# A change to a kernel

A Trainium2 kernel in Tile for eight cores. Each change is traced through the code before it is run; then its result is given, and at the end why.

## The inputs

From the reference program:

~~~python
kernel_name = 'mk_xattn_ffn_d1_seqx_r2_db2d44'
~~~

The reference program's inputs, by name, type and shape, before any split over the cores:

~~~text
x: bfloat16 [32, 512, 512]
ctx_1024: bfloat16 [32, 512, 512]
L0_xattn_Wq: bfloat16 [512, 512]
L0_xattn_bq: bfloat16 [512]
L0_xattn_Wk: bfloat16 [512, 512]
L0_xattn_bk: bfloat16 [512]
L0_xattn_Wv: bfloat16 [512, 512]
L0_xattn_bv: bfloat16 [512]
L0_ffn_gate_weight: bfloat16 [8, 512]
L0_ffn_ln_gamma: bfloat16 [512]
L0_ffn_ln_beta: bfloat16 [512]
L0_ffn_wi: bfloat16 [8, 512, 2048]
L0_ffn_wo: bfloat16 [8, 2048, 512]
L0_ffn_conf_w1: bfloat16 [256, 512]
L0_ffn_conf_b1: bfloat16 [256]
L0_ffn_conf_w2: bfloat16 [1, 256]
L0_ffn_conf_b2: bfloat16 [1]
L0_ffn_comp_w: bfloat16 [1, 512]
L0_ffn_comp_b: bfloat16 [1]
~~~

## The kernel

This version passes the check below. Parts that the changes do not touch are left out, as marked.

~~~python
import numpy as np
import ml_dtypes
import concourse.bass as bass
import concourse.tile as tile
from concourse import mybir
BF = mybir.dt.bfloat16
F32 = mybir.dt.float32
I32 = mybir.dt.int32
U32 = mybir.dt.uint32
U16 = mybir.dt.uint16
ALU = mybir.AluOpType
ACTF = mybir.ActivationFunctionType
AX = mybir.AxisListType
GROUPS = [list(range(8))]
S = 512
D = 512
NB = 4
RW = 516
EPS = 1e-5
OOB = 65535.0
def input_shard_spec():
    sh = ("core_a", "core_b", "hbm")
    return {
        "x": (sh, None, None),
        "ctx_1024": (sh, None, None),
    }
def _consts():
    lam = np.arange(S) / S
    alpha = float(np.clip(1.0 * (1.0 + 0.5 * (1.5 - 2.0) / 2.0), 0.1, 3.0))
    beta = 2 * 1 + 1 - 2 * 1.5
    wave = np.sin(alpha * lam) * np.cos(-2.0 * lam + beta * lam**2)
    sg = lambda z: 1.0 / (1.0 + np.exp(-z))
    b = lambda z: 0.9 * 0.5 + 0.1 * sg(z)
    ms = 0.4 * b(0.7) + 0.3 * b(0.8) + 0.3 * b(0.6)
    k = np.arange(S)
    kf = (k.astype(np.float32) + np.float32(1e-10)).astype(np.float64)
    G = np.exp(1j * 1.5 * np.arctan(np.log(kf))) ** 3
    Gs = (G + np.conj(G[(-k) % S])) / 2
    p = np.arange(128)
    tok = np.zeros((4, 128), np.int64)
    for h in range(2):
# ... lines 42 to 44 left out
    for l in range(2):
        n = p * 2 + l
        for par in range(2):
            ang = 2 * np.pi * np.outer(n, 2 * np.arange(128) + par) / S
            Fm[:, l, par, :128] = np.cos(ang)
            im = -np.sin(ang)
# ... lines 51 to 54 left out
    for fc in range(2):
        fr = 2 * np.arange(128) + fc
        for j in range(4):
            E = np.exp(2j * np.pi * np.outer(fr, tok[j]) / S) * (2.0 / S * Gs[fr])[:, None]
            if fc == 0:
                E[0] = 0
            E = E * (ms * ms * 0.5)
# ... lines 62 to 65 left out
    spec[0] = spec[2] = 1.0
    spec[1] = spec[3] = sgn.reshape(-1)
    wavef = (1 + 0.1 * wave)[tok].T
    return dict(F=Fm, Inv=Inv, spec=spec, wavef=wavef, ms=ms,
                gdc=float(Gs[0].real) / S, gny=float(Gs[256].real) / S, tok=tok)
def _bf(a):
    return np.ascontiguousarray(np.asarray(a, np.float64).astype(np.float32).astype(ml_dtypes.bfloat16))
def _f32(a):
    return np.ascontiguousarray(np.asarray(a, np.float32))
def kernel(tc: tile.TileContext, ins: dict, outs: list) -> None:
    nc = tc.nc
    C = _consts()
# ... lines 78 to 83 left out
    id_d = nc.inline_tensor(_bf(np.eye(128)), "cId")
    tri = np.zeros((128, 256))
    tri[:, :128] = np.triu(np.ones((128, 128)), 1)
    tri[:, 128:] = 1.0
    tri_d = nc.inline_tensor(_bf(tri), "cTri")
    io = np.tile(np.repeat(np.arange(128), 16), (128, 1))
    io_d = nc.inline_tensor(_bf(io), "cIota")
# ... lines 91 to 96 left out
                vals[r, :, 0, i * 4 + j] = (i * 4096 + r * 512 + n) // 128
                vals[r, :, 1, i * 4 + j] = n % 128 + 1
        rmask[r, 0, :r] = 1.0
        rmask[r, 0, 8:10] = (r, r + 8)
    vals_d = nc.inline_tensor(_bf(vals), "cVals")
    rmask_d = nc.inline_tensor(_f32(rmask), "cRmask")
    e8 = np.tile(np.concatenate([np.tri(8).reshape(-1), 8.0 - np.arange(8)]), (128, 1))
    e8_d = nc.inline_tensor(_f32(e8), "cE8")
    allg = nc.dram_tensor("allg", [NB * 8 * 512, RW], U16)
    from contextlib import ExitStack
    with ExitStack() as st:
        cp = st.enter_context(tc.sbuf_pool(name="cp", bufs=1))
        one = st.enter_context(tc.sbuf_pool(name="one", bufs=1))
# ... lines 110 to 113 left out
        def pxt(shape):
            t = px.tile([128, 512], F32, name="x1")
            n = int(np.prod(shape[1:]))
            return t[0:shape[0], 0:n]
        V, A, T, G, SY = nc.vector, nc.scalar, nc.tensor, nc.gpsimd, nc.sync
        pid = nc.sync.partition_id()
        def load(name, shape, dt, src):
            t = cp.tile(shape, dt, name=name)
            SY.dma_start(out=t[:], in_=src)
            return t
        xt_all, mt_all = [], [None] * NB
        for b in range(NB):
            xt_all.append(cp.tile([128, 4, 512], BF, name="xt%d" % b))
        def load_mt(eng, b):
            mt_all[b] = wk.tile([128, 4, 512], BF, name="mt", bufs=2)
            ld(eng, mt_all[b], "ctx_1024", b)
        def ld(eng, t, name, b):
            eng.dma_start(out=t[:].rearrange("p (h l) d -> p h (l d)", h=2), in_=ins[name][b].rearrange("(h p l) d -> p h (l d)", h=2, l=2))
        load_mt(SY, 0)
        ld(A, xt_all[0], "x", 0)
        Fc = load("Fc", [128, 2, 2, 256], BF, F_d[:, :, :, :])
        ident = load("ident", [128, 128], BF, id_d[:, :])
        Wr = [None] * 3
        for i, n in ((1, "k"), (0, "q"), (2, "v")):
            t = wk.tile([128, 4, 512], BF, name="E", bufs=3)
            (SY if n == "v" else A).dma_start(out=t[:], in_=ins["L0_xattn_W" + n].rearrange("(c p) i -> p c i", p=128))
            Wr[i] = t
        wav = load("wav", [128, 4], F32, wav_d[:, :])
        biasr = cp.tile([128, 3, 4], BF, name="biasr")
        for i, n in enumerate(("q", "k", "v")):
            SY.dma_start(out=biasr[:, i, :], in_=ins["L0_xattn_b" + n].rearrange("(c p) -> p c", p=128), allow_slow_non_contiguous=True)
        for b in range(1, NB):
            ld(SY, xt_all[b], "x", b)
            if b == 1:
                load_mt(SY, 1)
                Invc = load("Invc", [128, 4, 512], BF, Inv_d[:, :, :])
                specc = load("specc", [4, 512], BF, spec_d[:, :])
        tric = load("tric", [128, 256], BF, tri_d[:, :])
        gater = cp.tile([8, 512], BF, name="gater")
        SY.dma_start(out=gater[:], in_=ins["L0_ffn_gate_weight"][:, :])
        gbr = cp.tile([128, 2, 4], BF, name="gbr")
        SY.dma_start(out=gbr[:, 0, :], in_=ins["L0_ffn_ln_gamma"].rearrange("(c p) -> p c", p=128), allow_slow_non_contiguous=True)
        SY.dma_start(out=gbr[:, 1, :], in_=ins["L0_ffn_ln_beta"].rearrange("(c p) -> p c", p=128), allow_slow_non_contiguous=True)
        e8c = load("e8c", [128, 72], F32, e8_d[:, :])
        ioc = load("ioc", [128, 128, 16], BF, io_d[:, :].rearrange("p (k c) -> p k c", c=16))
        valc = load("valc", [128, 2, 16], BF, vals_d[bass.ds(pid, 1), :, :, :].rearrange("o p v c -> (o p) v c"))
        rmc = load("rmc", [1, 16], F32, rmask_d[bass.ds(pid, 1), :, :].rearrange("o p c -> (o p) c"))
        biasf = cp.tile([128, 3, 4], F32, name="biasf")
        gb = cp.tile([128, 2, 4], F32, name="gb")
        mhalf = cp.tile([128, 16], F32, name="mhalf")
        V.memset(mhalf[:], -0.5)
        mone = cp.tile([128, 16], F32, name="mone")
        V.memset(mone[:], -1.0)
        epst = cp.tile([128, 1], F32, name="epst")
        V.memset(epst[:], EPS)
        ones1 = cp.tile([1, 128], F32, name="ones1")
        V.memset(ones1[:], 1.0)
        def wtrans(i, cpy):
            wt = cp.tile([128, 4, 512], BF, name="WT%d" % i)
            for ic in range(4):
                ps = pm.tile([128, 512], F32, name="mm")
                pb = ps[:, 0:256].bitcast(BF)
                for oc in range(4):
                    T.transpose(pb[:, oc * 128:(oc + 1) * 128], Wr[i][:, oc, ic * 128:(ic + 1) * 128], ident[:])
                cpy(wt[:, ic, :], pb)
            return wt
        wi_t = [cp.tile([128, 4, 512], BF, name="wi%d" % k) for k in range(4)]
        wo_t = [cp.tile([128, 4, 512], BF, name="wo%d" % k) for k in range(4)]
        EX = cp.tile([128, 4, 4, 8], F32, name="EX")
        OH = cp.tile([128, 4, 4, 8], BF, name="OH")
        MV = cp.tile([128, 16, 2], F32, name="MV")
        SGm = cp.tile([128, 16], F32, name="SGm")
        NBm = cp.tile([128, 16], F32, name="NBm")
        qts = [None] * NB
        def xstats(b):
            bs = wk.tile([128, 4, 6], F32, name="bsx")
            for j in range(4):
                V.bn_stats(bs[:, j, :], xt_all[b][:, j, :])
            for j in range(4):
                V.bn_aggr(MV[:, b * 4 + j, :], bs[:, j, :])
        def xchain(eng, b0, b1):
# ... lines 195 to 197 left out
            def t(name):
                return one.tile([128, n], F32, name="%s_%d" % (name, b0))
            r, n2, om = t("xr"), t("xn"), t("xo")
            sg = SGm[:, sl]
            def p1():
                A.activation(r[:], var, ACTF.Sqrt, bias=epst[:, 0:1])
                A.activation(n2[:], var, ACTF.Sqrt, scale=512.0)
            def p2():
                if eng is V:
                    V.reciprocal(r[:], r[:])
                else:
                    G.tensor_tensor(r[:], r[:], mone[:, 0:n], ALU.pow)
                eng.tensor_tensor(n2[:], n2[:], r[:], ALU.mult)
            def p3():
                A.activation(om[:], n2[:], ACTF.Exp, scale=-1.0)
            def p4():
                eng.tensor_scalar(om[:], om[:], 1.0, None, ALU.add)
                if eng is V:
                    V.reciprocal(om[:], om[:])
                else:
                    G.tensor_tensor(om[:], om[:], mone[:, 0:n], ALU.pow)
                eng.tensor_scalar(sg, om[:], -3.9, None, ALU.mult)
                for _ in range(10):
                    if eng is V:
                        V.scalar_tensor_tensor(sg, sg, 3.9, sg, ALU.add, ALU.mult)
                    else:
                        G.tensor_scalar(om[:], sg, 3.9, None, ALU.add)
                        G.tensor_tensor(sg, sg, om[:], ALU.mult)
                eng.tensor_scalar(sg, sg, -0.1 / 3.9, 0.95, ALU.mult, ALU.add)
                sg3 = sg.rearrange("p (b j) -> p b j", j=4)
                eng.tensor_tensor(sg3, sg3, wav[:].unsqueeze(1).broadcast_to([128, b1 - b0, 4]), ALU.mult)
                eng.tensor_tensor(sg, sg, r[:], ALU.mult)
                eng.tensor_tensor(NBm[:, sl], mean, sg, ALU.mult)
                eng.tensor_scalar(NBm[:, sl], NBm[:, sl], -1.0, None, ALU.mult)
            return p1, p2, p3, p4
        def qapply(b, on_act):
            qt = wk.tile([128, 4, 512], BF, name="qt", bufs=2)
            for j in range(4):
                n = b * 4 + j
                if on_act:
                    A.activation(qt[:, j, :], xt_all[b][:, j, :], ACTF.Identity, bias=NBm[:, n:n + 1], scale=SGm[:, n:n + 1])
                else:
                    V.tensor_scalar(qt[:, j, :], xt_all[b][:, j, :], SGm[:, n:n + 1], NBm[:, n:n + 1], ALU.mult, ALU.add)
            qts[b] = qt
        def fold(src, tag):
            f = wk.tile([128, 4, 512], BF, name=tag)
            V.tensor_tensor(f[:, 0:2, :], src[:, 0:2, :], src[:, 2:4, :], ALU.add)
            V.tensor_tensor(f[:, 2:4, :], src[:, 0:2, :], src[:, 2:4, :], ALU.subtract)
            return f
        def dft(src, s, lo32):
            at = wk.tile([128, 4, 512], BF, name="at%d" % s)
            for c in range(4):
                ps = pm.tile([128, 512], F32, name="mm")
                pv = ps[:].rearrange("p (r f k) -> p r f k", r=2, f=2)
                for par in range(2):
                    for l in range(2):
                        T.matmul(pv[:, :, par, :], src[:, par * 2 + l, c * 128:(c + 1) * 128], Fc[:, l, par, :], start=(l == 0), stop=(l == 1))
                A.copy(at[:, c, :], ps[:])
                A.copy(lo32[:, s, c, :], ps[:, 0:512:256])
            return at
        def proj(o, src):
            E = wk.tile([128, 4, 2, 2, 128], BF, name="E", bufs=3)
            for ri in range(2):
                for fc in range(2):
                    ps = pm.tile([128, 512], F32, name="mm")
                    f0 = ri * 256 + fc * 128
                    for c in range(4):
                        T.matmul(ps[:], src[:, c, f0:f0 + 128], WT[o][:, c, :], start=(c == 0), stop=(c == 3))
                    A.copy(E[:, :, ri, fc, :], ps[:].rearrange("p (c k) -> p c k", c=4))
                    if ri:
                        A.mul(E[:, 2, ri, fc, :], ps[:, 256:384], -1.0)
            return E
        def combos(o, E, m=None):
            e = E[:].rearrange("p c r f k -> p c r (f k)")
            if m is None:
                m = wk.tile([128, 8, 256], BF, name="M%d" % o, bufs=1)
# ... lines 274 to 282 left out
        def spec_lo(lo32):
            lo = wk.tile([128, 2, 4, 4], BF, name="lo")
            V.tensor_copy(lo[:, :, :, 0:2], lo32[:])
            V.tensor_tensor(lo[:, :, :, 2:4], lo32[:], lo[:, :, :, 0:2], ALU.subtract)
            return lo
        def spec_proj(lo):
            spt = px.tile([128, 512], F32, name="x1")
            sp = spt[:, 0:48]
            for o in range(3):
                s = 1 if o == 0 else 0
                for c4 in range(4):
                    for c in range(4):
                        T.matmul(sp[:, (o * 4 + c4) * 4:(o * 4 + c4 + 1) * 4], WT[o][:, c, c4 * 128:(c4 + 1) * 128], lo[:, s, c, :], start=(c == 0), stop=(c == 3))
            spx = wk.tile([128, 3, 4, 4], F32, name="spx")
            A.copy(spx[:], sp.rearrange("p (o c k) -> p o c k", o=3, c=4))
            return spx
        def spec_ham(spx):
            spv = wk.tile([128, 3, 4, 2], F32, name="spv")
# ... lines 301 to 303 left out
            def ham(o, a, bb):
                t = wk.tile([128, 4, 4, 2], F32, name="hamt")
# ... lines 306 to 317 left out
            hq = wk.tile([128, 4, 2], F32, name="hq")
            ham(hq, spv[:, 0], spv[:, 1])
            hp = wk.tile([128, 4, 2], F32, name="hp")
# ... lines 321 to 323 left out
            hl = wk.tile([128, 4, 4], BF, name="hl")
            G.tensor_copy(hl[:, :, 0:2], hp[:])
            G.tensor_tensor(hl[:, :, 2:4], hp[:], hl[:, :, 0:2], ALU.subtract)
            return hl
        def matprod(a, bm, ops):
            t = wk.tile([128, 2, 2, 2, 1024], BF, name="T", bufs=1)
            c = wk.tile([128, 8, 256], BF, name="C", bufs=1)
# ... lines 331 to 335 left out
            def mul(p, l):
                V.tensor_tensor(t[:, p, l].rearrange("p i (q k) -> p i q k", q=4),
                                av[:, :, l, p, :].unsqueeze(2).broadcast_to([128, 2, 4, 256]),
                                bv[:, l].unsqueeze(1).broadcast_to([128, 2, 4, 256]), ALU.mult)
            for p in range(2):
                for l in range(2):
                    ops.append(lambda p=p, l=l: mul(p, l))
                ops.append(lambda p=p: V.tensor_tensor(u[:, p], tf[:, p, 0], tf[:, p, 1], ALU.add))
            ops.append(lambda: V.tensor_tensor(c[:, 0:8:2, :], uv[:, 0, :, 0], uv[:, 1, :, 1], ALU.subtract))
            ops.append(lambda: V.tensor_tensor(c[:, 1:8:2, :], uv[:, 0, :, 1], uv[:, 1, :, 0], ALU.add))
            return c
        def quat(c2):
            cv = c2[:].rearrange("p (e r) (f k) -> p e r f k", e=4, f=2)
            P = wk.tile([128, 2, 2, 4, 128], BF, name="P", bufs=1)
            V.tensor_tensor(P[:, :, :, 0, :], cv[:, 0], cv[:, 3], ALU.add)
            V.tensor_tensor(P[:, :, :, 3, :], cv[:, 2], cv[:, 1], ALU.subtract)
            V.tensor_tensor(P[:, 0, :, 1, :], cv[:, 0, 1], cv[:, 3, 1], ALU.subtract)
            V.tensor_tensor(P[:, 1, :, 1, :], cv[:, 3, 0], cv[:, 0, 0], ALU.subtract)
            V.tensor_tensor(P[:, 0, :, 2, :], cv[:, 1, 1], cv[:, 2, 1], ALU.add)
            V.scalar_tensor_tensor(P[:, 1, :, 2, :], cv[:, 1, 0], -1.0, cv[:, 2, 0], ALU.mult, ALU.subtract)
            return P
        def small(name):
            return wk.tile([128, 4], F32, name=name)
        def spec_rows(hl):
            spt = px.tile([128, 512], F32, name="x1")
            for c4 in range(4):
                T.matmul(spt[0:4, c4 * 128:(c4 + 1) * 128], hl[:, c4, :], ident[:], start=True, stop=True)
            spr = wk.tile([4, 512], BF, name="spr")
            A.copy(spr[:], spt[0:4, :])
            return spr
        def inverse(b, P, spr, hook=None):
            xps = []
            for j in range(4):
                if hook:
                    hook(j, xps)
                ps = px.tile([128, 512], F32, name="x1")
# ... lines 372 to 376 left out
            bs = wk.tile([128, 4, 6], F32, name="bsy")
            mv1 = wk.tile([128, 4, 2], F32, name="mvy")
            def stat(j):
                V.bn_stats(bs[:, j, :], xps[j][:])
                V.bn_aggr(mv1[:, j, :], bs[:, j, :])
            return xps, mv1, [lambda j=j: stat(j) for j in range(4)]
        def act_stats(xps, mv1):
            s12 = wk.tile([128, 2, 4], F32, name="s12")
            for j in range(4):
                jk = wk.tile([128, 512], BF, name="jk", bufs=1)
                A.activation(jk[:], xps[j][:], ACTF.Identity, accum_out=s12[:, 0, j:j + 1])
                A.activation(jk[:], xps[j][:], ACTF.Square, accum_out=s12[:, 1, j:j + 1])
            G.tensor_scalar(s12[:], s12[:], 1.0 / 512, None, ALU.mult)
            m2 = small("m2")
            G.tensor_tensor(m2[:], s12[:, 0, :], s12[:, 0, :], ALU.mult)
            G.tensor_tensor(m2[:], s12[:, 1, :], m2[:], ALU.subtract)
            G.tensor_scalar(mv1[:, :, 1], m2[:], 0.0, None, ALU.max)
            G.tensor_copy(mv1[:, :, 0], s12[:, 0, :])
        def ychain(mv1, eng):
            r1 = small("r1")
            eng.tensor_scalar(r1[:], mv1[:, :, 1], EPS, None, ALU.add)
            G.tensor_tensor(r1[:], r1[:], mhalf[:, 0:4], ALU.pow)
            onep = small("onep")
            eng.tensor_scalar(onep[:], r1[:], 1.0, None, ALU.add)
            nmr = small("nmr")
            eng.tensor_tensor(nmr[:], mv1[:, :, 0], r1[:], ALU.mult)
            eng.tensor_scalar(nmr[:], nmr[:], -1.0, None, ALU.mult)
            return r1, onep, nmr
        def ychain2(mv1, r1, onep, eng):
            r2 = small("r2")
            eng.tensor_tensor(r2[:], r1[:], r1[:], ALU.mult)
            eng.tensor_tensor(r2[:], r2[:], mv1[:, :, 1], ALU.mult)
            eng.tensor_scalar(r2[:], r2[:], EPS, None, ALU.add)
            G.tensor_tensor(r2[:], r2[:], mhalf[:, 0:4], ALU.pow)
            eng.tensor_tensor(r2[:], r2[:], r1[:], ALU.mult)
            ab = wk.tile([128, 2, 4], F32, name="ab", bufs=3)
            if True:
# ... lines 414 to 418 left out
        def put_ab(ab, rowu, eng):
            return eng.tensor_copy(rowu[:, :, 512:516].bitcast(F32).rearrange("p j k -> p k j"), ab[:])
        def base_rows(xps, onep, nmr):
            rowu = wk.tile([128, 4, RW], U16, name="row")
            row = rowu[:].bitcast(BF)
            def do(js):
                for j in js:
                    A.activation(row[:, j, 0:512], xps[j][:], ACTF.Identity, bias=nmr[:, j:j + 1], scale=onep[:, j:j + 1])
            return rowu, row, do
        def send_rows(b, rowu, first=None):
            agc = allg[b * 4096:(b + 1) * 4096, :].rearrange("(r n) w -> r n w", r=8)
            with tc.collective(replica_groups=GROUPS, shared_outs=[agc], sems=1, stream="rows%d" % (b % 2)) as cc:
                if first:
                    first()
                inc = cc.remote_dma_broadcast_einops(
                    allg[b * 4096:(b + 1) * 4096, :].rearrange("(r h p l) w -> r p h (l w)", r=8, h=2, l=2),
                    rowu[:].rearrange("p (h l) w -> p h (l w)", h=2),
                    remote_sem=cc.sems[0], repeat="R p h f -> S R p h f")
                cc.wait_inc(cc.sems[0], inc, acquire=[agc])
        def copy_out(b, r0=0, r1=8):
            agc = allg[b * 4096:(b + 1) * 4096, :].rearrange("(r n) w -> r n w", r=8)
            return SY.dma_start(out=out.rearrange("(r i n) d -> i r n d", r=8, i=4)[b, r0:r1], in_=agc[r0:r1, :, 0:512].bitcast(BF), cond=(pid == 0))
        def gate_t(row, tail=False):
            bTs = []
            for j in range(4):
                ps = (pm.tile([128, 512], F32, name="mm") if tail else px.tile([128, 512], F32, name="x1"))[:, 0:256].bitcast(BF)
                for c in range(4):
                    T.transpose(ps[:, c * 128:(c + 1) * 128], row[:, j, c * 128:(c + 1) * 128], ident[:])
                bT = wk.tile([128, 512], BF, name="bT", bufs=4)
                A.copy(bT[:], ps)
                bTs.append(bT)
            return bTs
        def gating(bTs):
            zp = px.tile([128, 512], F32, name="x1")
            for j in range(4):
                for c in range(4):
                    T.matmul(zp[:, j * 16:(j + 1) * 16], bTs[j][:, c * 128:(c + 1) * 128], gG[:, c, :], start=(c == 0), stop=(c == 3))
            zs = wk.tile([128, 4, 16], F32, name="zs")
            A.copy(zs[:], zp[:, 0:64].rearrange("p (j k) -> p j k", j=4))
            return zs
        def choose(b, zs, ab, exps=None):
            lg = wk.tile([128, 4, 8], F32, name="lg", bufs=4)
            bc = lambda ap: ap.unsqueeze(2).broadcast_to([128, 4, 8])
            bc1 = lambda ap: ap.unsqueeze(1).broadcast_to([128, 4, 8])
            V.tensor_tensor(lg[:], zs[:, :, 0:8], zs[:, :, 8:16], ALU.add)
            V.tensor_tensor(lg[:], lg[:], bc(ab[:, 0, :]), ALU.mult)
            t2 = wk.tile([128, 4, 8], F32, name="t2")
# ... lines 466 to 469 left out
            V.reduce_max(mx[:], lg[:], AX.X)
            V.tensor_tensor(lg[:], lg[:], bc(mx[:]), ALU.subtract)
            ex = lambda: A.activation(EX[:, b], lg[:], ACTF.Exp)
            ex() if exps is None else exps.append(ex)
            V.tensor_scalar(t2[:], lg[:], 0.0, None, ALU.is_equal)
            V.tensor_tensor(t2[:], t2[:], bc1(e8c[:, 64:72]), ALU.mult)
            V.reduce_max(mx[:], t2[:], AX.X)
            V.tensor_tensor(OH[:, b], t2[:], bc(mx[:]), ALU.is_equal)
        def lo_tile():
            return wk.tile([128, 2, 4, 2], F32, name="lo32")
        def after(i, j, why):
            tc.add_manual_dep(i.ins, j.ins.name, mybir.DependencyInfo(mybir.DependencyClass.Sync, mybir.DependencyReason.DATA), reason=why)
        def wload(tiles, name, reg, eng=SY, **kw):
            out_ = []
            for k in range(4):
                if name == "L0_ffn_wi":
                    src = ins[name][bass.ds(reg, 1), :, k * 512:(k + 1) * 512]
                else:
                    src = ins[name][bass.ds(reg, 1), k * 512:(k + 1) * 512, :]
                out_.append(eng.dma_start(out=tiles[k][:], in_=src.rearrange("o (c p) i -> (o p) c i", p=128), **kw))
            return out_
        zt = cp.tile([128, 512], BF, name="zt")
        V.memset(zt[:], 0.0)
        dum = cp.tile([128, 1], F32, name="dum")
        with tc.manual_schedule(engines={mybir.EngineType.PE, mybir.EngineType.Activation, mybir.EngineType.DVE, mybir.EngineType.Pool}):
# ... lines 495 to 498 left out
            WT = [None] * 3
            mf = fold(mt_all[0], "mtf")
            xstats(0)
            lo32 = lo_tile()
            c0 = xchain(V, 0, 1)
            atm = dft(mf, 0, lo32)
            c0[0]()
            c0[1]()
            c0[2]()
            WT[1] = wtrans(1, V.tensor_copy)
            Ek = proj(1, atm)
            c0[3]()
            qapply(0, False)
            qf = fold(qts[0], "qtf")
            WT[0] = wtrans(0, A.copy)
            combos_k = combos(1, Ek)
            xstats(1)
            c1 = xchain(V, 1, 2)
            atq = dft(qf, 1, lo32)
            c1[0]()
            c1[1]()
            c1[2]()
            Eq = proj(0, atq)
            mf = fold(mt_all[1], "mtf")
            lo = spec_lo(lo32)
            c1[3]()
            WT[2] = wtrans(2, A.copy)
            Ev = proj(2, atm)
            combos_v = wk.tile([128, 8, 256], BF, name="M2", bufs=1)
# ... lines 528 to 530 left out
            for b in range(NB):
                last = b + 1 == NB
                if b + 2 < NB:
                    load_mt(SY, b + 2)
                if b > 1:
                    copy_out(b - 2, 0, 5) if b > 2 else None
                if pend:
                    spx = spec_proj(lo)
# ... lines 539 to 542 left out
                if pend:
                    xps, mv1, st_ops = inverse(b - 1, *pend)
                    act_stats(xps, mv1)
                    r1, onep, nmr = ychain(mv1, G)
                    rowu, row, base = base_rows(xps, onep, nmr)
                combos_q = combos(0, Eq)
# ... lines 549 to 552 left out
                for i in range(n1):
                    ops[i]()
                    if b == 0 and i in (3, 5):
                        xstats(2 if i == 3 else 3)
                if b == 0:
                    combos(2, Ev, combos_v)
# ... lines 559 to 569 left out
                    def late():
                        abs_.append(ychain2(mv1, r1, onep, G))
                        abs_.append(put_ab(abs_[0], rowu, G))
# ... lines 573 to 578 left out
                if last:
                    A.activation(dum[:], epst[:], ACTF.Sqrt)
                    warm = pm.tile([128, 512], F32, name="mm")
                    for _ in range(26):
                        T.matmul(warm[:], zt[:, 0:128], zt[:], start=True, stop=True)
                if not last:
                    if b == 0:
                        gG = cp.tile([128, 4, 16], BF, name="gG")
                        ST = cp.tile([128, 16], F32, name="ST")
                        ps = px.tile([128, 512], F32, name="x1")[:, 0:256].bitcast(BF)
                        for c in range(4):
                            T.transpose(ps[:, c * 128:c * 128 + 8], gater[:, c * 128:(c + 1) * 128], ident[0:8, 0:8])
                        gT = cp.tile([128, 4, 8], F32, name="gT")
                        A.copy(gT[:], ps.rearrange("p (c k) -> p c k", c=4)[:, :, 0:8])
                        gf = cp.tile([128, 2, 4, 8], F32, name="gf")
                        for w in range(2):
                            G.tensor_tensor(gf[:, w], gT[:], gb[:, w, :].unsqueeze(2).broadcast_to([128, 4, 8]), ALU.mult)
                        ghl = cp.tile([128, 2, 2, 4, 8], BF, name="ghl")
# ... lines 597 to 613 left out
                P = quat(c2_)
# ... lines 615 to 619 left out
                if b == 1:
                    zs = gating(bTs)
                    choose(0, zs, ab, exps)
                    pef = one.tile([1, 9], F32, name="pef")
                    V.tensor_tensor(pef[:, 0:8], OH[0:1, 0, 0, :], e8c[0:1, 64:72], ALU.mult)
                    V.reduce_sum(pef[:, 8:9], pef[:, 0:8], AX.X)
                    pei = one.tile([1, 1], I32, name="pei")
                    V.tensor_scalar(pei[:], pef[:, 8:9], -1.0, 8.0, ALU.mult, ALU.add)
                    hv_ = one.tile([1, 2], F32, name="hv_")
# ... lines 629 to 631 left out
                    cnt = one.tile([1, 16], F32, name="cnt")
# ... lines 633 to 667 left out
            yb = wk.tile([128, 4, 512], BF, name="qt", bufs=2)
            bTs = []
            def turn(j, xps):
                ps = pm.tile([128, 512], F32, name="mm")[:, 0:256].bitcast(BF)
                for c in range(4):
                    T.transpose(ps[:, c * 128:(c + 1) * 128], yb[:, j, c * 128:(c + 1) * 128], ident[:])
                bT = wk.tile([128, 512], BF, name="bT", bufs=4)
                A.copy(bT[:], ps)
                bTs.append(bT)
            zsps = []
            row = rowu[:].bitcast(BF)
            def hook(j, xps):
                if j == 1:
                    zsps.append(gate_t(row, True))
                if j == 2:
                    zsps.append(gating(zsps[0]))
                if j:
                    A.copy(yb[:, j - 1, :], xps[j - 1][:])
                if j > 1:
                    turn(j - 2, xps)
# ... lines 688 to 706 left out
            aby, ab = wk.tile([128, 2, 4], F32, name="aby"), wk.tile([128, 2, 4], F32, name="abz")
# ... lines 708 to 716 left out
            def late_ab():
                V.reciprocal(ab[:, 1, :], onep[:])
                V.tensor_tensor(ab[:, 0, :], aby[:, 0, :], ab[:, 1, :], ALU.mult)
                V.scalar_tensor_tensor(ab[:, 1, :], mv1[:, :, 0], -1.0, ab[:, 0, :], ALU.mult, ALU.mult)
                put_ab(ab, rowu, V)
            SG = one.tile([128, 8, 8], BF, name="SG")
# ... lines 723 to 729 left out
            cntall = one.tile([1, 8, 16], F32, name="cntall")
# ... lines 731 to 741 left out
            smx = one.tile([128, 16], F32, name="smx")
            V.reduce_sum(smx[:], EX[:].rearrange("p b j e -> p (b j) e"), AX.X)
            WGf = one.tile([128, 16], F32, name="WGf")
            V.reciprocal(WGf[:], smx[:])
            WG = one.tile([128, 16], BF, name="WG")
            V.tensor_copy(WG[:], WGf[:])
            rk = one.tile([128, 8, 2, 8], F32, name="rk")
# ... lines 749 to 751 left out
            ot = one.tile([1, 3, 8], F32, name="ot")
            cm = one.tile([1, 8, 8], F32, name="cm")
# ... lines 754 to 759 left out
            warm = pm.tile([128, 512], F32, name="mm")
            for _ in range(22):
                T.matmul(warm[:], zt[:, 0:128], zt[:], start=True, stop=True)
            otb = one.tile([128, 24], F32, name="otb")
            cpi = V.tensor_copy(otb[:], otp)
            offs, tot, first = otb[:, 0:8], otb[:, 8:16], otb[:, 16:24]
            rk2 = one.tile([128, 16, 8], F32, name="rk2")
            V.tensor_tensor(rk2[:], rk[:].rearrange("p g l e -> p (g l) e"), offs.unsqueeze(1).broadcast_to([128, 16, 8]), ALU.add)
            ue = one.tile([128, 8], F32, name="ue")
# ... lines 769 to 771 left out
            icm = one.tile([128, 8, 8], F32, name="icm")
            V.tensor_tensor(icm[:], e8c[:, 0:64].rearrange("p (a b) -> p a b", a=8), ue[:].unsqueeze(1).broadcast_to([128, 8, 8]), ALU.mult)
            rks = one.tile([128, 16], F32, name="rks")
            V.reduce_sum(rks[:], rk2[:], AX.X)
            incl = one.tile([128, 8], F32, name="incl")
            V.reduce_sum(incl[:], icm[:], AX.X)
            rki = one.tile([128, 16], I32, name="rki")
            V.tensor_copy(rki[:], rks[:])
            idx = one.tile([128, 2, 8], F32, name="idx")
            exc = one.tile([128, 8], F32, name="exc")
            V.tensor_tensor(exc[:], incl[:], ue[:], ALU.subtract)
            fo = one.tile([128, 9], F32, name="fo")
# ... lines 784 to 787 left out
            hl_i = one.tile([128, 2, 16], I32, name="hl_i")
# ... lines 789 to 791 left out
            rb = one.tile([128, 2, 8], F32, name="rb")
            V.tensor_scalar(rb[:], idx[:], 7.5, -60.0, ALU.is_ge, ALU.mult)
            hl_f = one.tile([128, 2, 16], F32, name="hl_f")
            V.tensor_copy(hl_f[:], hl_i[:])
            V.scalar_tensor_tensor(rb[:], idx[:], 8.0, rb[:], ALU.mult, ALU.add)
            hs = one.tile([128, 16], F32, name="hs")
            V.tensor_scalar(hs[:], rks[:], 511.5, None, ALU.is_ge)
            er2 = one.tile([128, 2, 16, 8], F32, name="er2")
            V.tensor_tensor(er2[:], ohf.unsqueeze(1).broadcast_to([128, 2, 16, 8]), rb[:].unsqueeze(2).broadcast_to([128, 2, 16, 8]), ALU.mult)
            nk = one.tile([128, 16], F32, name="nk")
            V.tensor_scalar(nk[:], rks[:], 1023.5, 200.0, ALU.is_ge, ALU.mult)
            er = one.tile([128, 2, 16], F32, name="er")
            V.reduce_sum(er[:], er2[:], AX.X)
            V.tensor_tensor(nk[:], nk[:], hl_f[:, 1, :], ALU.add)
            V.tensor_tensor(er[:, 1, :], er[:, 1, :], er[:, 0, :], ALU.subtract)
            V.tensor_tensor(nk[:], nk[:], er[:, 0, :], ALU.add)
            V.tensor_tensor(er[:, 1, :], er[:, 1, :], hs[:], ALU.mult)
            hib = one.tile([128, 16], BF, name="hib")
            V.tensor_tensor(hib[:], nk[:], er[:, 1, :], ALU.add)
            uni = one.tile([1, 4], I32, name="uni")
            def units():
                un = one.tile([1, 2, 8], F32, name="un")
                us = one.tile([1, 2, 2], F32, name="us")
                V.tensor_scalar(us[:, 0, :], rmc[:, 8:10], fo[0:1, 8:9], None, ALU.add)
                V.tensor_scalar(us[:, 1, :], us[:, 0, :], incl[0:1, 7:8], incl[0:1, 7:8], ALU.is_ge, ALU.mult)
                V.tensor_tensor(us[:, 0, :], us[:, 0, :], us[:, 1, :], ALU.subtract)
                V.tensor_tensor(un[:], incl[0:1, :].unsqueeze(1).broadcast_to([1, 2, 8]), us[:, 0, :].unsqueeze(2).broadcast_to([1, 2, 8]), ALU.is_le)
                ui = one.tile([1, 4], F32, name="ui")
                V.reduce_sum(ui[:, 0:2], un[:], AX.X)
# ... lines 821 to 824 left out
            hl_b = one.tile([128, 2, 16], BF, name="hl_b")
            V.tensor_copy(hl_b[:, 0, :], hl_f[:, 0, :])
            big = wk.tile([128, 2, 2, 2, 1024], BF, name="T", bufs=1)
# ... lines 828 to 831 left out
            tps = [pxt([128, 128]), pxt([64, 128])]
            V.tensor_tensor(loh, ioc[:], hl_b[:, 0, :].unsqueeze(1).broadcast_to([128, 128, 16]), ALU.is_equal)
            V.tensor_tensor(hoh, ioc[:, 0:64, :], hib[:].unsqueeze(1).broadcast_to([128, 64, 16]), ALU.is_equal)
            for v in range(3):
                w_ = WG[:] if v == 2 else valc[:, v, :]
                V.tensor_tensor(hv[:, v], hoh, w_.unsqueeze(1).broadcast_to([128, 64, 16]), ALU.mult)
                if v:
                    lh = hv[:, 0:2].rearrange("p v k c -> p (v k) c") if v == 1 else hv[:, 2]
                    for c in range(16):
                        T.matmul(tps[v - 1], lh[:, :, c], loh[:, :, c], start=(c == 0), stop=(c == 15))
            units()
            tb = one.tile([64, 3, 128], BF, name="tb")
            for v in range(3):
                tbi = V.tensor_copy(tb[:, v, :], tps[1] if v == 2 else tps[0][v * 64:(v + 1) * 64, :])
            tball = one.tile([8, 8, 384], BF, name="tball")
            with tc.collective(replica_groups=GROUPS, shared_outs=[tball[:]], sems=1, stream="small") as cc:
# ... lines 848 to 853 left out
            ends = one.tile([8, 2, 2], F32, name="ends")
            eni = V.reduce_sum(ends[:], tball[:].rearrange("p r (v k) -> p v k r", v=3)[:, 0:2, 0:128:127, :], AX.X)
            endx = one.tile([8, 2, 2, 8], BF, name="endx")
            V.tensor_tensor(endx[:], ends[:].unsqueeze(3).broadcast_to([8, 2, 2, 8]), ident[0:8, 0:8].unsqueeze(1).unsqueeze(1).broadcast_to([8, 2, 2, 8]), ALU.mult)
            ip2 = pxt([128, 32])
            T.matmul(ip2, tric[0:8, 128:256], endx[:].rearrange("p v s t -> p (v s t)"), start=True, stop=True)
            for _ in range(11):
                T.matmul(warm[:], zt[:, 0:128], zt[:], start=True, stop=True)
            iv = one.tile([128, 3, 24], F32, name="iv")
            ivi = V.tensor_copy(iv[:, :, 0:8], ip.rearrange("p (v t) -> p v t", v=3))
            gf_ = one.tile([128, 8], F32, name="gf_")
            V.scalar_tensor_tensor(gf_[:], iv[:, 0, 0:8], 128.0, iv[:, 1, 0:8], ALU.mult, ALU.add)
            gidx = one.tile([128, 8], I32, name="gidx")
            V.tensor_scalar(gidx[:], gf_[:], -1.0, 0.0, ALU.add, ALU.max)
        wst.close()
        wk = st.enter_context(tc.sbuf_pool(name="fk", bufs=2, reuse_waits="tile"))
        ci = copy_out(NB - 2, 0, 2)
        after(ci, cpi, "the counts go first on the DMA engines")
        need = nc.sync.value_load(uni[0:1, 3:4], min_val=0, max_val=1)
        e0 = nc.sync.value_load(uni[0:1, 0:1], min_val=0, max_val=7)
        wi2 = [wk.tile([128, 4, 512], BF, name="wi2%d" % k, bufs=1) for k in range(4)]
        wo2 = [wk.tile([128, 4, 512], BF, name="wo2%d" % k, bufs=1) for k in range(4)]
        wl = wload(wi_t, "L0_ffn_wi", e0, cond=(need > 0))
        after(wl[1], tbi, "the table goes first on the DMA engines")
        ci = copy_out(1, 7, 8)
        after(ci, eni, "the table goes first on the DMA engines")
        nun = nc.values_load(uni[0:1, 2:3], min_val=0, max_val=16)
        rws, gis = [], []
        def gather(gt):
            rw = wk.tile([128, RW], U16, name="rw", bufs=8)
            gis.append(G.indirect_dma_start(out=rw[:], out_offset=None, in_=allg[:, :], in_offset=bass.IndirectOffsetOnAxis(ap=gidx[:, gt:gt + 1].bitcast(U32), axis=0)))
            rws.append(rw)
        for gt in range(4):
            gather(gt)
        V.tensor_copy(iv[:, 0:2, 8:24], ip2.rearrange("p (v k) -> p v k", v=2))
        ai = one.tile([128, 3, 24], I32, name="ai")
# ... lines 890 to 893 left out
        af = one.tile([128, 3, 24], F32, name="af")
        V.tensor_copy(af[:], ai[:])
        sf = one.tile([128, 24], F32, name="sf")
        V.tensor_tensor(sf[:], af[:, 0, :], af[:, 1, :], ALU.add)
        V.tensor_tensor(sf[:], sf[:], af[:, 2, :], ALU.add)
        V.scalar_tensor_tensor(sf[:], sf[:], 128.0, iv[:, 1, :], ALU.mult, ALU.add)
        V.tensor_scalar(sf[:], sf[:], -1.0, 0.0, ALU.add, ALU.max)
        un4 = one.tile([128, 2, 4], F32, name="un4")
        V.tensor_tensor(un4[:, :, 0], sf[:, 19:24:4], sf[:, 8:16:4], ALU.subtract)
        V.tensor_scalar(un4[:, :, 0], un4[:, :, 0], 511.0, None, ALU.is_equal)
        emp = one.tile([128, 8], F32, name="emp")
        V.tensor_scalar(emp[:], iv[:, 1, 0:8], 0.5, None, ALU.is_lt)
        emp2 = emp[:].rearrange("p (u t) -> p u t", t=4)
        V.tensor_tensor(emp2, emp2, un4[:, :, 0:1].broadcast_to([128, 2, 4]), ALU.max)
        V.scalar_tensor_tensor(sf[:, 0:8], emp[:], OOB, sf[:, 0:8], ALU.mult, ALU.add)
        V.tensor_tensor(un4[:, :, 1], sf[:, 8:16:4], un4[:, :, 0], ALU.mult)
        V.scalar_tensor_tensor(un4[:, :, 2], iv[:, 1, 8:16:4], 0.5, un4[:, :, 0], ALU.is_ge, ALU.subtract)
        V.memset(un4[0:1, :, 3], 0.0)
        sidx = one.tile([128, 8], I32, name="sidx")
        sdi = V.tensor_copy(sidx[:], sf[:, 0:8])
        mall = one.tile([1, 8, 8], F32, name="mall")
        with tc.collective(replica_groups=GROUPS, shared_outs=[mall[:]], sems=1, stream="small") as cc:
            inc = cc.remote_dma_broadcast_einops(mall[:], un4[0:1].rearrange("p u k -> p (u k)"), remote_sem=cc.sems[0], repeat="R p f -> S p R f")
            cc.wait_inc(cc.sems[0], inc, acquire=[mall[:]])
        zero1 = one.tile([1, 1], F32, name="zero1")
        V.tensor_scalar(zero1[:], rmc[:, 8:9], 0.5, None, ALU.is_lt)
        mz = one.tile([1, 8, 8], F32, name="mz")
        G.tensor_scalar(mz[:], mall[:], zero1[:, 0:1], None, ALU.mult)
        ma = one.tile([1, 8], F32, name="ma")
        m4 = one.tile([1, 4, 8], F32, name="m4")
        G.tensor_tensor(m4[:], mz[:, 0:4, :], mz[:, 4:8, :], ALU.add)
        G.tensor_tensor(m4[:, 0:2, :], m4[:, 0:2, :], m4[:, 2:4, :], ALU.add)
        G.tensor_tensor(ma[:], m4[:, 0, :], m4[:, 1, :], ALU.add)
        mi = one.tile([1, 9, 8], I32, name="mi")
        G.tensor_copy(mi[:, 0:8, :], mz[:])
        G.tensor_copy(mi[:, 8, :], ma[:])
        after(wl[2], sdi, "the gathers go first on the DMA engines")
        ci = copy_out(NB - 2, 2, 8)
        after(ci, sdi, "the gathers go first on the DMA engines")
        wl = wload(wo_t, "L0_ffn_wo", e0, cond=(need > 0))
        after(wl[0], sdi, "the gathers go first on the DMA engines")
        e1 = G.value_load(uni[0:1, 1:2], min_val=0, max_val=7)
        nun_g = G.value_load(uni[0:1, 2:3], min_val=0, max_val=16)
        many = nun > 8
        def vl(eng, e, k, hi):
            return eng.value_load(mi[0:1, e, k:k + 1], min_val=0, max_val=hi)
        def no_dep(i):
            tc.declare_no_dep(i.ins, group="scat", reason="every token row is written once")
            tc.add_to_no_dep_group("scat", i.ins)
        def scatters(rnd, frxs, any_):
            with tc.If(any_ > 0):
                for e in range(8):
                    de = nc.values_load(mi[0:1, e, rnd * 4 + 2:rnd * 4 + 3], min_val=0, max_val=1)
                    with tc.If(de > 0):
                        for t in range(4):
                            no_dep(G.indirect_dma_start(out=out, out_offset=bass.IndirectOffsetOnAxis(ap=frxs[t][:, e, 512:514].bitcast(U32), axis=0), in_=frxs[t][:, e, 0:512].bitcast(BF), in_offset=None, bounds_check=16383, oob_is_err=False))
        def ffn(rnd, wi, wo):
            frxs = []
            if rnd == 0:
                copy_out(NB - 1, 0, 4)
            runs = [(vl(SY, e, rnd * 4, 1), vl(SY, e, rnd * 4 + 1, 15872)) for e in range(8)]
            if rnd == 0:
                copy_out(NB - 1, 4, 8)
            any_ = nc.values_load(mi[0:1, 8, rnd * 4 + 2:rnd * 4 + 3], min_val=0, max_val=8)
            groups = ((0, 1), (1, 1), (2, 2))
            def prep(t0, nt):
                tokT = wk.tile([128, 4, 256], BF, name="tokT")
                for t in range(nt):
                    rw = rws[rnd * 4 + t0 + t]
                    tk = wk.tile([128, 512], BF, name="tk")
                    rf = rw[:, 512:516].bitcast(F32)
                    V.tensor_scalar(tk[:], rw[:, 0:512].bitcast(BF), rf[:, 0:1], rf[:, 1:2], ALU.mult, ALU.add)
                    ps = px.tile([128, 512], F32, name="x1")[:, 0:256].bitcast(BF)
                    for c in range(4):
                        T.transpose(ps[:, c * 128:(c + 1) * 128], tk[:, c * 128:(c + 1) * 128], ident[:])
                    for c in range(4):
                        V.tensor_scalar(tokT[:, c, t * 128:(t + 1) * 128], ps[:, c * 128:(c + 1) * 128], gb[:, 0, c:c + 1], gb[:, 1, c:c + 1], ALU.mult, ALU.add)
                return tokT
            tokT = prep(*groups[0])
            for g, (t0, nt) in enumerate(groups):
                N = nt * 128
                hT = wk.tile([128, 16, 256], BF, name="hT")
                for ic in range(16):
                    ps = pm.tile([128, 512], F32, name="mm")
# ... lines 978 to 982 left out
                for t in range(nt):
                    gt = rnd * 4 + t0 + t
                    tt = t0 + t
                    frx = wk.tile([128, 8, 514], U16, name="frx", bufs=4)
                    frxs.append(frx)
                    for c0, c1 in ((0, 512),):
                        ps = px.tile([128, 512], F32, name="x1")
                        for ic in range(16):
                            T.matmul(ps[:, c0:c1], hT[:, ic, t * 128:(t + 1) * 128], wo[ic // 4][:, ic % 4, c0:c1], start=(ic == 0), stop=(ic == 15))
                        w = c1 - c0
                        lastc = c1 == 512
                        fin = wk.tile([128, w + 2 * lastc], U16, name="fin%d_%d" % (tt, c0), bufs=1)
                        V.scalar_tensor_tensor(fin[:, 0:w].bitcast(BF), ps[:, c0:c1], iv[:, 2, gt:gt + 1], rws[gt][:, c0:c1].bitcast(BF), ALU.mult, ALU.add)
                        if lastc:
                            fi = V.tensor_copy(fin[:, w:w + 2].bitcast(I32), sidx[:, gt:gt + 1])
                        if rnd == 0 and tt == 0:
                            wload(wi2, "L0_ffn_wi", e1, G, cond=nun_g > 8)
                            wload(wo2, "L0_ffn_wo", e1, G, cond=nun_g > 8)
                        dst = frx[:, :, c0:c1 + 2 * lastc]
                        with tc.collective(replica_groups=GROUPS, shared_outs=[dst], sems=1, stream="big%d_%d" % (tt, c0)) as cc:
                            inc = cc.remote_dma_broadcast_einops(dst, fin[:], remote_sem=cc.sems[0], repeat="R p f -> S p R f")
                            cc.wait_inc(cc.sems[0], inc, acquire=[dst])
                        if tt == 3:
                            runs = [(vl(G, e, rnd * 4, 1), vl(G, e, rnd * 4 + 1, 15872)) if e % 2 else runs[e] for e in range(8)]
                        for e in range(8):
                            run, r0 = runs[e]
                            eng = G if tt == 3 and e % 2 else SY
                            no_dep(eng.dma_start(out=out[tt * 128:15872 + 128 * (tt + 1), :][bass.ds(r0, 128), c0:c1], in_=frx[:, e, c0:c1].bitcast(BF), cond=(run > 0)))
            scatters(rnd, frxs, any_)
        ffn(0, wi_t, wo_t)
        with tc.If(many):
            for gt in range(4, 8):
                gather(gt)
            ffn(1, wi2, wo2)
~~~

## The check

Each version is built for the chip and then run in the instruction-level simulator with its race detector on. The run must end, and the outputs must be finite and agree with the reference within bounds. A version can fail by a data race, a semaphore race, a deadlock, NaN or inf, wrong values, a read of memory that it has not written, or a refusal by the build. The simulator fills memory that was never written with NaN and refuses most reads of bytes that still belong to an earlier tile. Tile gives a tile its slot at its first write; tiles of one tag take their slots in the order in which the code first writes them, while other ready work may be reordered; a deadlock over slots is found when the kernel is built.

## Change 1, to the kernel above

~~~diff
--- before.py
+++ after.py
@@ -18,6 +18,7 @@
 RW = 516
 EPS = 1e-5
 OOB = 65535.0
+NORUN = 15872
 def input_shard_spec():
     sh = ("core_a", "core_b", "hbm")
     return {
@@ -100,7 +101,9 @@
         rmask[r, 0, 8:10] = (r, r + 8)
     vals_d = nc.inline_tensor(_bf(vals), "cVals")
     rmask_d = nc.inline_tensor(_f32(rmask), "cRmask")
-    e8 = np.tile(np.concatenate([np.tri(8).reshape(-1), 8.0 - np.arange(8)]), (128, 1))
+    blk = np.array([r * 2048 + b * 512 - NORUN for b in (2, 3) for r in range(8)], np.float64)
+    blk[15] = 1.0
+    e8 = np.tile(np.concatenate([np.tri(8).reshape(-1), 8.0 - np.arange(8), blk]), (128, 1))
     e8_d = nc.inline_tensor(_f32(e8), "cE8")
     allg = nc.dram_tensor("allg", [NB * 8 * 512, RW], U16)
     from contextlib import ExitStack
@@ -154,7 +157,7 @@
         gbr = cp.tile([128, 2, 4], BF, name="gbr")
         SY.dma_start(out=gbr[:, 0, :], in_=ins["L0_ffn_ln_gamma"].rearrange("(c p) -> p c", p=128), allow_slow_non_contiguous=True)
         SY.dma_start(out=gbr[:, 1, :], in_=ins["L0_ffn_ln_beta"].rearrange("(c p) -> p c", p=128), allow_slow_non_contiguous=True)
-        e8c = load("e8c", [128, 72], F32, e8_d[:, :])
+        e8c = load("e8c", [128, 88], F32, e8_d[:, :])
         ioc = load("ioc", [128, 128, 16], BF, io_d[:, :].rearrange("p (k c) -> p k c", c=16))
         valc = load("valc", [128, 2, 16], BF, vals_d[bass.ds(pid, 1), :, :, :].rearrange("o p v c -> (o p) v c"))
         rmc = load("rmc", [1, 16], F32, rmask_d[bass.ds(pid, 1), :, :].rearrange("o p c -> (o p) c"))
@@ -435,9 +438,9 @@
                     rowu[:].rearrange("p (h l) w -> p h (l w)", h=2),
                     remote_sem=cc.sems[0], repeat="R p h f -> S R p h f")
                 cc.wait_inc(cc.sems[0], inc, acquire=[agc])
-        def copy_out(b, r0=0, r1=8):
+        def copy_out(b, r0=0, r1=8, cond=None):
             agc = allg[b * 4096:(b + 1) * 4096, :].rearrange("(r n) w -> r n w", r=8)
-            return SY.dma_start(out=out.rearrange("(r i n) d -> i r n d", r=8, i=4)[b, r0:r1], in_=agc[r0:r1, :, 0:512].bitcast(BF), cond=(pid == 0))
+            return SY.dma_start(out=out.rearrange("(r i n) d -> i r n d", r=8, i=4)[b, r0:r1], in_=agc[r0:r1, :, 0:512].bitcast(BF), cond=(pid == 0) if cond is None else cond)
         def gate_t(row, tail=False):
             bTs = []
             for j in range(4):
@@ -901,12 +904,13 @@
         un4 = one.tile([128, 2, 4], F32, name="un4")
         V.tensor_tensor(un4[:, :, 0], sf[:, 19:24:4], sf[:, 8:16:4], ALU.subtract)
         V.tensor_scalar(un4[:, :, 0], un4[:, :, 0], 511.0, None, ALU.is_equal)
+        V.scalar_tensor_tensor(un4[:, :, 0], sf[:, 8:16:4], NORUN - 0.5, un4[:, :, 0], ALU.is_lt, ALU.mult)
         emp = one.tile([128, 8], F32, name="emp")
         V.tensor_scalar(emp[:], iv[:, 1, 0:8], 0.5, None, ALU.is_lt)
         emp2 = emp[:].rearrange("p (u t) -> p u t", t=4)
         V.tensor_tensor(emp2, emp2, un4[:, :, 0:1].broadcast_to([128, 2, 4]), ALU.max)
         V.scalar_tensor_tensor(sf[:, 0:8], emp[:], OOB, sf[:, 0:8], ALU.mult, ALU.add)
-        V.tensor_tensor(un4[:, :, 1], sf[:, 8:16:4], un4[:, :, 0], ALU.mult)
+        V.scalar_tensor_tensor(un4[:, :, 1], sf[:, 8:16:4], -float(NORUN), un4[:, :, 0], ALU.add, ALU.mult)
         V.scalar_tensor_tensor(un4[:, :, 2], iv[:, 1, 8:16:4], 0.5, un4[:, :, 0], ALU.is_ge, ALU.subtract)
         V.memset(un4[0:1, :, 3], 0.0)
         sidx = one.tile([128, 8], I32, name="sidx")
@@ -919,16 +923,23 @@
         V.tensor_scalar(zero1[:], rmc[:, 8:9], 0.5, None, ALU.is_lt)
         mz = one.tile([1, 8, 8], F32, name="mz")
         G.tensor_scalar(mz[:], mall[:], zero1[:, 0:1], None, ALU.mult)
+        eq = one.tile([1, 16, 8], F32, name="eq")
+        G.tensor_tensor(eq[:], e8c[0:1, 72:88].unsqueeze(2).broadcast_to([1, 16, 8]), mz[:, :, 1].unsqueeze(1).broadcast_to([1, 16, 8]), ALU.is_equal)
+        G.tensor_tensor(eq[:, :, 0:4], eq[:, :, 0:4], eq[:, :, 4:8], ALU.add)
+        G.tensor_tensor(eq[:, :, 0:2], eq[:, :, 0:2], eq[:, :, 2:4], ALU.add)
+        G.tensor_tensor(eq[:, :, 0], eq[:, :, 0], eq[:, :, 1], ALU.add)
+        bi = one.tile([1, 16], I32, name="bi")
+        G.tensor_scalar(bi[:], eq[:, :, 0], 0.5, zero1[:, 0:1], ALU.is_lt, ALU.mult)
+        G.tensor_scalar(mz[:, :, 1:8:4], mz[:, :, 1:8:4], float(NORUN), None, ALU.add)
+        mi = one.tile([1, 9, 8], I32, name="mi")
+        G.tensor_copy(mi[:, 0:8, :], mz[:])
         ma = one.tile([1, 8], F32, name="ma")
         m4 = one.tile([1, 4, 8], F32, name="m4")
         G.tensor_tensor(m4[:], mz[:, 0:4, :], mz[:, 4:8, :], ALU.add)
         G.tensor_tensor(m4[:, 0:2, :], m4[:, 0:2, :], m4[:, 2:4, :], ALU.add)
         G.tensor_tensor(ma[:], m4[:, 0, :], m4[:, 1, :], ALU.add)
-        mi = one.tile([1, 9, 8], I32, name="mi")
-        G.tensor_copy(mi[:, 0:8, :], mz[:])
         G.tensor_copy(mi[:, 8, :], ma[:])
-        after(wl[2], sdi, "the gathers go first on the DMA engines")
-        ci = copy_out(NB - 2, 2, 8)
+        ci = copy_out(NB - 2, 2, 4)
         after(ci, sdi, "the gathers go first on the DMA engines")
         wl = wload(wo_t, "L0_ffn_wo", e0, cond=(need > 0))
         after(wl[0], sdi, "the gathers go first on the DMA engines")
@@ -950,10 +961,10 @@
         def ffn(rnd, wi, wo):
             frxs = []
             if rnd == 0:
-                copy_out(NB - 1, 0, 4)
-            runs = [(vl(SY, e, rnd * 4, 1), vl(SY, e, rnd * 4 + 1, 15872)) for e in range(8)]
-            if rnd == 0:
-                copy_out(NB - 1, 4, 8)
+                for k in range(4, 16):
+                    fl = SY.value_load(bi[0:1, k:k + 1], min_val=0, max_val=1)
+                    copy_out(2 + k // 8, k % 8, k % 8 + 1, cond=(fl > 0))
+            runs = [vl(SY, e, rnd * 4 + 1, NORUN) for e in range(8)]
             any_ = nc.values_load(mi[0:1, 8, rnd * 4 + 2:rnd * 4 + 3], min_val=0, max_val=8)
             groups = ((0, 1), (1, 1), (2, 2))
             def prep(t0, nt):
@@ -1003,11 +1014,11 @@
                             inc = cc.remote_dma_broadcast_einops(dst, fin[:], remote_sem=cc.sems[0], repeat="R p f -> S p R f")
                             cc.wait_inc(cc.sems[0], inc, acquire=[dst])
                         if tt == 3:
-                            runs = [(vl(G, e, rnd * 4, 1), vl(G, e, rnd * 4 + 1, 15872)) if e % 2 else runs[e] for e in range(8)]
+                            runs = [vl(G, e, rnd * 4 + 1, NORUN) if e % 2 else runs[e] for e in range(8)]
                         for e in range(8):
-                            run, r0 = runs[e]
+                            r0 = runs[e]
                             eng = G if tt == 3 and e % 2 else SY
-                            no_dep(eng.dma_start(out=out[tt * 128:15872 + 128 * (tt + 1), :][bass.ds(r0, 128), c0:c1], in_=frx[:, e, c0:c1].bitcast(BF), cond=(run > 0)))
+                            no_dep(eng.dma_start(out=out[tt * 128:15872 + 128 * (tt + 1), :][bass.ds(r0, 128), c0:c1], in_=frx[:, e, c0:c1].bitcast(BF), cond=(r0 < NORUN)))
             scatters(rnd, frxs, any_)
         ffn(0, wi_t, wo_t)
         with tc.If(many):
~~~

### Trace

1. The hunks, in order.
 - `NORUN = 15872` is a new constant.
 - `blk`, 16 values, is appended to `e8`; `blk[15] = 1.0`.
 - `e8c` grows from 72 to 88 F32 columns.
 - `copy_out` takes an optional `cond`.
 - `un4[:, :, 0]` gets an extra factor, and `un4[:, :, 1]` becomes (start − NORUN) · flag.
 - After the collective, Pool computes the new tiles `eq` [1,16,8] F32 and `bi` [1,16] I32. `mz` columns 1 and 5 get NORUN added, and `mi` is filled before `ma`.
 - `after(wl[2], sdi, ...)` is dropped, and `copy_out(NB - 2, 2, 8)` becomes `2, 4`.
 - In `ffn`, twelve conditional copies replace the two copies of batch 3. `runs` holds only the start.
 - The run DMAs use `cond=(r0 < NORUN)`.

2. Constant shape: `np.tri(8).reshape(-1)` is 64 values, then 8, then 16, which makes 88. The tile and the load both say 88. Old readers use 0:64 and 64:72, whose contents keep their places. The new reader uses 72:88, written by the same `load`.

3. Block numbering: `blk` runs over b in (2, 3), then r in 0..7, so entry k has b = 2 + k//8 and r = k%8. The copy loop uses `copy_out(2 + k // 8, k % 8, k % 8 + 1, ...)`, the same mapping. For k = 4: 4·2048 + 1024 − 15872 = −6656. For k = 8: 1536 − 15872 = −14336. For k = 15: 14336 + 1536 − 15872 = 0, replaced by 1.0. The destination `(r i n)` with i=4 places row r·2048 + b·512 + n, so the block start in `out` agrees.

4. Are all rows still written? Batch 2: `copy_out(NB - 2, 0, 2)` and `(2, 4)` take r = 0..3, and k = 4..7 take r = 4..7. Batch 3: k = 8..15 take r = 0..7. Entries `bi[0..3]` are never read. Coverage is complete if a block is skipped only when something else writes it.

5. What encodes "no run"? The flag is (end − start == 511) times (start < 15871.5). With flag 0, column 1 is (start − 15872)·0, a zero, perhaps negative; after the mask by `zero1` it is still zero, and adding NORUN gives 15872. With flag 1 and start 8192, the value is −7680, and after adding, 8192. All are whole numbers far below 2^24, so F32 holds them exactly. A zero cannot equal any `blk` entry, because the only zero entry was replaced; 1.0 cannot be met either, since a flagged value is at most −1.

6. A run that starts at 15872: can its rows be lost? The new line sets its flag to 0 before `emp2`, `un4[:, :, 1]` and `un4[:, :, 2]` read it. So `emp` does not push its indices to OOB, and `un4[:, :, 2]` becomes 1 − 0 = 1, which enables `de > 0` and the indirect scatter for that core. `blk[15]` never matches, so block 15 is also copied beforehand. The rows arrive by scatter.

7. Does skipping match the run's writes? `eq` compares only `mz[:, :, 1]`, which is unit 0 of each core, i.e. round 0. `ffn(0, ...)` runs unconditionally. For a match with start s, the four tiles write `out[tt*128: ...][ds(s,128)]` at s, s+128, s+256 and s+384: exactly the 512 rows of the block, each under `r0 < NORUN`. Round 1 runs, column 5, never suppress a copy, so a round 1 that is not executed costs nothing. Runs not aligned to a block match nothing and their blocks are copied.

8. The reduction: `eq` 8 columns fold 4+4, 2+2, 1+1 into column 0. The folds update in place with output equal to the first input; the second input is disjoint (0:4 against 4:8). All lie on partition 0, so one Q7 core serves them. `bi` = (sum < 0.5)·zero1, either 0 or 1, inside `max_val=1`.

9. Other cores: `zero1` is 1 only where `rmc[8]` = r is below 0.5, that is core 0. Elsewhere `mz` is 0, column 1 is 15872, no run DMA fires, and `bi` is 0, so no conditional copy fires. That equals the former `pid == 0` gating. `copy_out` with `cond` omitted still uses `pid == 0`.

10. Order on Pool: does `eq` read `mz` before NORUN is added? Yes: the add follows `bi` in the code, and the tracker sees the write after read on `mz`. `mi` is copied after the add. `ma` now sums the shifted columns too, but only columns 2 and 6 of row 8 are read (`rnd * 4 + 2`), and those are untouched by `1:8:4`. `mi` is allocated once and written before any `vl`.

11. Range of loads: `vl(..., NORUN)` admits 0..15872, and values are a real start below 15872 or exactly 15872. The slice has 15872 + 128 rows, so start 15872 with 128 rows still fits. Column 0, the old run flag, is no longer loaded; `mi` keeps the slot harmlessly. Every reader in `runs`, including the Pool variant for odd e at `tt == 3`, was changed to a bare start.

12. Could a copy race with a run write or scatter? Only run and scatter DMAs enter group "scat". Copies are plain writes to `out`, traced earlier in program order, so the dependency to the later writes remains and becomes a semaphore wait. The Trainium skill says DMAs are not ordered by sharing a queue, only by the completion semaphore; that wait is what Tile emits here. The twelve copies touch disjoint rows of `out` and only read `allg`, which was acquired by the row collectives.

13. Does dropping `after(wl[2], sdi, ...)` remove a needed wait? The reason string concerns priority on the DMA engines. `wl[2]` reads `wi` weights at `e0` and writes `wi_t[2]`; neither depends on `sidx`. Its readers in `ffn` are tracked through the tile. No slot or data relation goes away.

14. Operand legality: the Pool operations are on SBUF only. `e8c[0:1, 72:88]` and `mz[:, :, 1]` broadcast to [1,16,8] with legal free steps and partition 0. `G.tensor_scalar(bi, ..., 0.5, zero1[:, 0:1], ...)` mixes an immediate and a pointer scalar; the Trainium skill does not say anything against it on Pool. `V.scalar_tensor_tensor` operands all start at partition 0, so its SBUF inputs share a quadrant.

15. Space and registers: about 640 bytes more per partition (64 + 512 + 64). Parts of the pools are left out, so no total can be formed. Live run registers drop from 16 to 8, while each `fl` is used by one copy.

16. Weighing: no fault was found. The riskiest new access is the skipped copy of a batch-3 or batch-2 block, which leaves `out` rows to be written only by the run DMAs. It is closed by `eq` comparing round-0 starts alone, together with `cond=(r0 < NORUN)` on four tiles covering the same 512 rows, and by `blk[15] = 1.0` for the sentinel collision. The remaining doubt is unseen space and the builder's view of is_equal and the mixed scalars on Pool. The forecast is a pass.

Verdict before the run: it passes the check (chance of passing: 83 in 100).

### Result

The version was refused by the build.

~~~text
AssertionError: tensor_tensor on nc.gpsimd: is_equal with in0 dt.float32, in1 dt.float32 and out dt.float32 has no Pool-engine datapath: with a floating-point out the Pool engine runs only pow, or add, subtract and mult on floating-point inputs (neuron-cc: NCC_IBIR766 "the Pool engine only supports pow/add/subtract/mult for float TensorTensor", or NCC_IXCG966 / NCC_IXCG083 when in0 is a 32- or 64-bit integer); use nc.vector.tensor_tensor
~~~

## Trying a fix

The message refuses a `tensor_tensor` on `nc.gpsimd`: `is_equal` with in0, in1 and out all float32. That is the line `G.tensor_tensor(eq[:], e8c[0:1, 72:88]..., mz[:, :, 1]..., ALU.is_equal)`, new in the change; `e8c`, `mz` and `eq` are F32 tiles. Step 14 checked memory and shapes there, not the operation. The repair can make the same 0/1 table on an engine whose `tensor_tensor` compares, before `mz` gains NORUN, so that line moves to Vector; the three add folds are allowed on Pool and stay. The other new Pool comparison is the `is_lt` that fills `bi`. The message judges only TensorTensor, so its refusal is not shown. It moves too, as sum < `zero1`: sums are whole and non-negative, so this equals (sum < 0.5) times `zero1`.

~~~diff
--- before.py
+++ after.py
@@ -925,10 +925,10 @@
         G.tensor_scalar(mz[:], mall[:], zero1[:, 0:1], None, ALU.mult)
         eq = one.tile([1, 16, 8], F32, name="eq")
-        G.tensor_tensor(eq[:], e8c[0:1, 72:88].unsqueeze(2).broadcast_to([1, 16, 8]), mz[:, :, 1].unsqueeze(1).broadcast_to([1, 16, 8]), ALU.is_equal)
+        V.tensor_tensor(eq[:], e8c[0:1, 72:88].unsqueeze(2).broadcast_to([1, 16, 8]), mz[:, :, 1].unsqueeze(1).broadcast_to([1, 16, 8]), ALU.is_equal)
         G.tensor_tensor(eq[:, :, 0:4], eq[:, :, 0:4], eq[:, :, 4:8], ALU.add)
         G.tensor_tensor(eq[:, :, 0:2], eq[:, :, 0:2], eq[:, :, 2:4], ALU.add)
         G.tensor_tensor(eq[:, :, 0], eq[:, :, 0], eq[:, :, 1], ALU.add)
         bi = one.tile([1, 16], I32, name="bi")
-        G.tensor_scalar(bi[:], eq[:, :, 0], 0.5, zero1[:, 0:1], ALU.is_lt, ALU.mult)
+        V.tensor_scalar(bi[:], eq[:, :, 0], zero1[:, 0:1], None, ALU.is_lt)
         G.tensor_scalar(mz[:, :, 1:8:4], mz[:, :, 1:8:4], float(NORUN), None, ALU.add)
         mi = one.tile([1, 9, 8], I32, name="mi")
~~~

Both comparisons now run on Vector, which already compares F32 tensors and takes pointer scalars in this kernel; Pool keeps only adds, a multiply and copies. No tile is added. The new crossings between Pool and Vector on `mz` and `eq` are tracked accesses, so Tile supplies the waits, including the one before NORUN is added. What remains is what the refusal hid: twelve conditional copies with their registers, the condition `r0 < NORUN`, and unseen SBUF space. A pass is more likely than not. Chance of passing: 80 in 100.

The patched version passed the check.

The pass confirms that the comparison builds on Vector and that the copies and runs beside it agree with the reference in the simulator; the patched version was not run on a chip. The patch cures the fault for the check and keeps the skipped copies. It gives up doing this short chain on Pool alone, adding waits between Pool and Vector. Whether `bi` had to move was not tested alone.

## Why change 1 failed

The engine and the output dtype decide the case together: for a floating-point output, Pool's `tensor_tensor` takes only power and, on floating-point inputs, add, subtract and multiply. The rule comes from the build's message. Before the change, no printed `G.tensor_tensor` compared anything; the printed tensor comparisons stood on `V`. The refusal came before simulation, so the failing version's values and ordering were never tested.

On a chip. The build refuses this version, so no program exists and nothing reaches a chip.

The trace in hindsight. Step 14 went wrong. It took up this very instruction, saying "The Pool operations are on SBUF only" and that the broadcasts have "legal free steps and partition 0", and passed it on memory, shape and partition. The operation itself was never tested against the engine. Step 16 then named "the builder's view of is_equal" as a doubt and still forecast a pass.

The printed kernel gave a hint: the visible `tensor_tensor` calls on `G` use only `mult`, `add`, `subtract` and `pow`, while the printed `is_equal`, `is_le` and `max` forms of `tensor_tensor` stand on `V`. That pattern suggests a limit but does not prove it; the exact rule appears only in the message.

The arithmetic of steps 3, 5, 7 and 8 stands, and the patched version keeps its logic: with whole, non-negative sums, the test against `zero1` gives the same `bi` as step 8.

To carry over. When a change puts a new `tensor_tensor` on Pool, check the ALU operation together with the input and output dtypes, besides memory and shape: with a floating-point output only pow, or add, subtract and mult on floating-point inputs, are built, and a comparison such as `is_equal` is refused.
